# A change to a kernel

A Trainium2 kernel in Tile. Each change is traced through the code before it is run; then its result is given, and at the end why.

## The inputs

From the reference program:

~~~python
kernel_name = 'mk_adaln_d2_jaxref_r8_933ce2'
~~~

The reference program's inputs, by name, type and shape:

~~~text
L0_attn_hidden_states: float32 [1, 1024, 256]
L0_attn_q_a_w: float32 [192, 256]
L0_attn_q_a_ln_w: float32 [192]
L0_attn_q_b_w: float32 [3072, 192]
L0_attn_kv_a_w: float32 [1088, 256]
L0_attn_kv_a_ln_w: float32 [64]
L0_attn_kv_b_w: float32 [4096, 64]
L0_attn_o_w: float32 [256, 2048]
L0_attn_sp_q_w: float32 [256, 256]
L0_attn_sp_k_w: float32 [256, 256]
L0_attn_sp_v_w: float32 [256, 256]
L0_attn_sp_o_w: float32 [256, 256]
L0_attn_gate_w: float32 [2, 256]
L0_attn_gate_b: float32 [2]
L0_ffn_Wg: float32 [8, 256, 256]
L0_ffn_Wu: float32 [8, 256, 256]
L0_ffn_Wd: float32 [8, 256, 256]
L0_ffn_Wr: float32 [256, 8]
L0_ffn_temperature: float32 [1]
L0_c: float32 [1, 256]
L0_wmod: float32 [256, 1536]
L1_attn_Wq: float32 [256, 256]
L1_attn_bq: float32 [256]
L1_attn_Wk: float32 [256, 256]
L1_attn_bk: float32 [256]
L1_attn_Wv: float32 [256, 256]
L1_attn_bv: float32 [256]
L1_attn_Wo: float32 [256, 256]
L1_attn_bo: float32 [256]
L1_ffn_shared_w1: float32 [2, 256, 176]
L1_ffn_shared_b1: float32 [2, 176]
L1_ffn_shared_w2: float32 [2, 176, 256]
L1_ffn_shared_b2: float32 [2, 256]
L1_ffn_routed_w1: float32 [16, 256, 176]
L1_ffn_routed_b1: float32 [16, 176]
L1_ffn_routed_w2: float32 [16, 176, 256]
L1_ffn_routed_b2: float32 [16, 256]
L1_ffn_centroids: float32 [16, 256]
L1_ffn_bias: float32 [16]
L1_c: float32 [1, 256]
L1_wmod: float32 [256, 1536]
~~~

## The kernel

This version passes the check below. Parts that the changes do not touch are left out, as marked.

~~~python
from contextlib import ExitStack
import concourse.bass as bass
import concourse.tile as tile
from concourse import mybir
from concourse.masks import make_causal_mask, make_identity
from concourse._compat import with_exitstack
F32 = mybir.dt.float32
AF = mybir.ActivationFunctionType
ALU = mybir.AluOpType
AX = mybir.AxisListType
P = 128
T = 1024
NT = T // P
HID = 256
NH = 16
DN, DR, DV = 128, 64, 128
QR, KVR = 192, 64
PW = 32
NG = NH * PW // P
LN_EPS, RMS_EPS = 1e-5, 1e-6
NE0 = 8
NE1, TOPK1 = 16, 4
FF1 = 176
ZONE_LO, ZONE_HI, ZONE_C = 0.5 - 0.2876820724517809, 0.5, 0.36787944117144233
MASKED = -1e30
@with_exitstack
def adaln_two_layers(ctx: ExitStack, tc: tile.TileContext, a: dict, out: bass.AP):
    nc = tc.nc
    pool = lambda name, bufs=1, **kw: tc.tile_pool(name=name, bufs=bufs, **kw)
    base = ctx.enter_context(pool("base"))
    small = ctx.enter_context(pool("small", 4))
    tmp = ctx.enter_context(pool("tmp", 3))
    ew = ctx.enter_context(pool("ew", 3))
    psum = ctx.enter_context(pool("psum", 2, space=bass.MemoryType.PSUM))
    sc_tile = lambda: psum.tile([P, T], F32, tag="sc", name="sc")
    mm_tile = lambda: psum.tile([P, 512], F32, tag="mm", name="mm")
    av_tile = lambda: psum.tile([P, 512], F32, tag="av", name="av")
    turn = [0]
    def evacuate(dst, src):
        turn[0] ^= 1
        if turn[0]:
            nc.scalar.copy(dst, src)
        else:
            nc.vector.tensor_copy(dst, src)
    x = base.tile([P, NT, HID], F32, name="x")
    xv = a["x"].rearrange("o (t p) d -> p (o t) d", p=P)
    for i in range(2):
        nc.sync.dma_start(x[:, 4 * i : 4 * i + 4, :], xv[:, 4 * i : 4 * i + 4, :])
    cT = base.tile([P, 4], F32, name="cT")
    nc.sync.dma_start(cT[:, 0:2], a["c0"].rearrange("o (k p) -> p (o k)", p=P))
    nc.sync.dma_start(cT[:, 2:4], a["c1"].rearrange("o (k p) -> p (o k)", p=P))
    ident = base.tile([P, P], F32, name="ident")
    make_identity(nc, ident)
    cmask = base.tile([P, P], F32, name="cmask")
    make_causal_mask(nc, cmask, MASKED)
    ranks_first = {}
    for n in (NE0, NE1):
        low = base.tile([P, n, n], F32, tag=f"low{n}", name=f"low{n}")
        nc.gpsimd.memset(low, 1.0)
        nc.gpsimd.affine_select(
            out=low, in_=low, compare_op=ALU.is_ge, fill=0.0, base=-1,
            pattern=[[1, n], [-1, n]], channel_multiplier=0,
        )
        ranks_first[n] = low
    cs = base.tile([P, 4], F32, name="cs")
    nc.scalar.activation(cs, cT, AF.Silu)
    modT, gates_bc, shift_bc = [], [], None
    with pool("wmod", 2) as wmp:
        for l in range(2):
            wm = wmp.tile([P, 2, 6 * HID], F32, name="wm")
            nc.sync.dma_start(wm, a[f"wmod{l}"].rearrange("(k p) m -> p k m", p=P))
            crep = wmp.tile([P, 2, P], F32, name="crep")
            nc.vector.tensor_copy(crep, cs[:, 2 * l : 2 * l + 2].unsqueeze(2).to_broadcast([P, 2, P]))
            pm = mm_tile()
            for i in range(12):
                for k in range(2):
# ... lines 77 to 80 left out
            mt = base.tile([P, 12], F32, tag=f"modT{l}", name=f"modT{l}")
# ... lines 82 to 92 left out
            g = wmp.tile([P, 512], F32, name="g")
            nc.vector.tensor_copy(g, pg)
            sign = wmp.tile([P, 512], F32, name="sign")
            nc.vector.tensor_scalar(sign, g, 0.0, 2.0, ALU.is_ge, ALU.mult)
            nc.vector.tensor_scalar_add(sign, sign, -1.0)
            mag = wmp.tile([P, 512], F32, name="mag")
            nc.vector.scalar_tensor_tensor(mag, g, -1.0, g, ALU.mult, ALU.max)
            gb = base.tile([P, 512], F32, tag=f"gbc{l}", name=f"gbc{l}")
            nc.vector.scalar_tensor_tensor(gb, mag, 0.25, sign, ALU.max, ALU.mult)
            gates_bc.append(gb)
            if l == 1:
# ... lines 104 to 108 left out
                shift_bc = base.tile([P, 512], F32, name="shift_bc")
                nc.vector.tensor_copy(shift_bc[:, :HID], pb[:, :HID])
                nc.vector.tensor_scalar_add(shift_bc[:, HID:], pb[:, HID:], 1.0)
    hT = base.tile([P, 2, T], F32, name="hT")
    def layernorm(l, which, keep=None):
        mt = modT[l]
        s0 = 6 * which
        for i in range(2):
            st = small.tile([P, 4, 6], F32, name="st")
            mv = small.tile([P, 4, 2], F32, name="mv")
            for t in range(4):
                nc.vector.bn_stats(st[:, t, :], x[:, 4 * i + t, :])
                nc.vector.bn_aggr(mv[:, t, :], st[:, t, :])
            rs = small.tile([P, 4], F32, name="rs")
            nc.vector.tensor_scalar_add(rs, mv[:, :, 1], LN_EPS)
            sd = small.tile([P, 4], F32, name="sd")
            nc.scalar.activation(sd, rs, AF.Sqrt)
            rstd = small.tile([P, 4], F32, name="rstd")
            nc.vector.reciprocal(rstd, sd)
            pts = [mm_tile() for _ in range(2)]
            for t in range(4):
                tt = 4 * i + t
                n = tmp.tile([P, HID], F32, name="n") if keep is None else keep[:, tt, :]
                nc.vector.tensor_scalar(
                    n, x[:, tt, :], mv[:, t, 0:1], rstd[:, t : t + 1], ALU.subtract, ALU.mult
                )
                if keep is not None:
                    nc.vector.tensor_mul(n, n, shift_bc[:, HID:])
                    nc.vector.tensor_add(n, n, shift_bc[:, :HID])
                for k in range(2):
                    nc.tensor.transpose(pts[k][:, t * P : (t + 1) * P], n[:, k * P : (k + 1) * P], ident)
            for k in range(2):
                dst = hT[:, k, i * 512 : (i + 1) * 512]
                if keep is None:
                    nc.scalar.activation(
                        dst, pts[k], AF.Identity,
                        bias=mt[:, s0 + k : s0 + k + 1], scale=mt[:, s0 + 2 + k : s0 + 3 + k],
                    )
                else:
                    evacuate(dst, pts[k])
    def softmax_transposed(pp, sc, nk, pt, qi):
        nmax = small.tile([P, 1], F32, name="nmax")
        nc.vector.tensor_reduce(nmax, sc[:, :nk], AX.X, ALU.max, negate=True)
        pr = pp.tile([P, T], F32, name="pr")
        ssum = small.tile([P, 1], F32, name="ssum")
        nc.scalar.activation(pr[:, :nk], sc[:, :nk], AF.Exp, bias=nmax, accum_out=ssum)
        rsum = small.tile([P, 1], F32, name="rsum")
        nc.vector.reciprocal(rsum, ssum)
        nc.vector.tensor_scalar_mul(pr[:, :nk], pr[:, :nk], rsum)
        for k0 in range(0, nk // P, 4):
            n = min(4, nk // P - k0)
            ptp = mm_tile()
            for i in range(n):
                nc.tensor.transpose(
                    ptp[:, i * P : (i + 1) * P], pr[:, (k0 + i) * P : (k0 + i + 1) * P], ident
                )
            evacuate(
                pt[:, k0 : k0 + n, qi * P : (qi + 1) * P],
                ptp[:, : n * P].rearrange("p (k q) -> p k q", q=P),
            )
    def small_projections(wp, qkv, ws, scale_q):
        wt = []
        for name in ws:
            w = wp.tile([P, 2, 512], F32, tag=name, name=name)
            nc.sync.dma_start(w, a[name].rearrange("(k p) m -> p k m", p=P))
            wt.append(w)
        qT = qkv.tile([P, NG, T], F32, name="qT")
        kT = qkv.tile([P, NG, T], F32, name="kT")
        v = qkv.tile([P, NT, 512], F32, name="v")
        for dst, w, put in ((qT, wt[0], scale_q[0]), (kT, wt[1], scale_q[1])):
            for g in range(NG):
                for i in range(2):
                    ps = mm_tile()
                    for k in range(2):
                        nc.tensor.matmul(
                            ps, w[:, k, g * P : (g + 1) * P], hT[:, k, i * 512 : (i + 1) * 512],
                            start=(k == 0), stop=(k == 1),
                        )
                    put(dst[:, g, i * 512 : (i + 1) * 512], ps, g)
        for t in range(NT):
            ps = mm_tile()
            for k in range(2):
                nc.tensor.matmul(
                    ps, hT[:, k, t * P : (t + 1) * P], wt[2][:, k, :], start=(k == 0), stop=(k == 1)
                )
            evacuate(v[:, t, :], ps)
        return qT, kT, v
    def small_attention(pp, ptp, qT, kT, v, ctxT, kd, causal, bv=None):
        for g in range(NG):
            for qg in range(2):
                av = av_tile()
                for j in range(4):
                    rows = slice(PW * j, PW * j + kd)
                    pt = ptp.tile([P, NT, 512], F32, name="pt")
                    for qi in range(4):
                        qt = 4 * qg + qi
                        nk = (qt + 1) * P if causal else T
                        sc = sc_tile()
                        for c0 in range(0, nk, 512):
                            c1 = min(nk, c0 + 512)
                            nc.tensor.matmul(
                                sc[:, c0:c1], qT[rows, g, qt * P : (qt + 1) * P], kT[rows, g, c0:c1],
                                start=True, stop=True,
                            )
                        if causal:
                            diag = sc[:, qt * P : (qt + 1) * P]
                            nc.vector.tensor_add(diag, diag, cmask)
                        softmax_transposed(pp, sc, nk, pt, qi)
                    nkc = 4 * qg + 4 if causal else NT
                    h = 4 * g + j
                    for kc in range(nkc):
                        q0 = max(0, kc - 4 * qg) * P if causal else 0
                        nc.tensor.matmul(
                            av[PW * j : PW * (j + 1), q0:], v[:, kc, h * PW : (h + 1) * PW], pt[:, kc, q0:],
                            start=(kc == 0), stop=(kc == nkc - 1),
                        )
                dst = ctxT[:, g, qg * 512 : (qg + 1) * 512]
                if bv is None:
                    evacuate(dst, av)
                else:
                    nc.vector.tensor_scalar_add(dst, av, bv[:, g : g + 1])
    layernorm(0, 0)
    acc = base.tile([P, NT, HID], F32, name="acc")
    with pool("l0a") as l0, pool("pp", 2) as pp, pool("pt", 2) as ptpool:
        wA = l0.tile([P, 2, QR + KVR + 2], F32, name="wA")
        nc.sync.dma_start(wA, a["wA"].rearrange("(k p) m -> p k m", p=P))
        lnw = l0.tile([P, 2], F32, name="lnw")
        nc.sync.dma_start(lnw, a["lnw"].rearrange("(k p) -> p k", p=P))
        gate_b = l0.tile([P, 2], F32, name="gate_b")
        nc.sync.dma_start(gate_b, a["gate_b"].partition_broadcast(P))
        q0T = l0.tile([P, T], F32, name="q0T")
        mixT = l0.tile([P, T], F32, name="mixT")
        lg = l0.tile([P, NT, 2], F32, name="lg")
        gsm = l0.tile([P, NT, 2], F32, name="gsm")
        with pool("lowrank") as lr:
            qa = lr.tile([P, NT, QR + KVR], F32, name="qa")
            sq = lr.tile([P, NT, 2], F32, name="sq")
            junk = lr.tile([P, QR], F32, name="junk")
            for t in range(NT):
                ps = mm_tile()
                for k in range(2):
                    nc.tensor.matmul(
                        ps[:, : QR + KVR + 2], hT[:, k, t * P : (t + 1) * P], wA[:, k, :],
                        start=(k == 0), stop=(k == 1),
                    )
# ... lines 254 to 259 left out
            sd = lr.tile([P, NT, 2], F32, name="sdq")
            nc.scalar.activation(sd, sq, AF.Sqrt)
            rn = lr.tile([P, NT, 2], F32, name="rn")
            nc.vector.reciprocal(rn, sd)
            for i in range(2):
                pts = [mm_tile() for _ in range(2)]
                for j in range(4):
                    t = 4 * i + j
                    nc.vector.tensor_scalar_mul(qa[:, t, :QR], qa[:, t, :QR], rn[:, t, 0:1])
                    nc.vector.tensor_scalar_mul(qa[:, t, QR:], qa[:, t, QR:], rn[:, t, 1:2])
                    for k in range(2):
                        nc.tensor.transpose(
                            pts[k][:, j * P : (j + 1) * P], qa[:, t, k * P : (k + 1) * P], ident
                        )
                for k, dst in enumerate((q0T, mixT)):
                    nc.scalar.activation(
                        dst[:, i * 512 : (i + 1) * 512], pts[k], AF.Copy, scale=lnw[:, k : k + 1]
                    )
            gm = lr.tile([P, NT], F32, name="gm")
            nc.vector.tensor_reduce(gm, lg, AX.X, ALU.max)
            nc.vector.tensor_sub(lg, lg, gm.unsqueeze(2).to_broadcast([P, NT, 2]))
            nc.scalar.activation(gsm, lg, AF.Exp)
            gs = lr.tile([P, NT], F32, name="gs")
            nc.vector.tensor_reduce(gs, gsm, AX.X, ALU.add)
            nc.vector.reciprocal(gs, gs)
            nc.vector.tensor_mul(gsm, gsm, gs.unsqueeze(2).to_broadcast([P, NT, 2]))
        with pool("pat") as pat:
            wo = pat.tile([P, NG, HID], F32, name="wo")
            put_q = lambda dst, ps, g: nc.scalar.mul(dst, ps, 0.25)
            put_k = lambda dst, ps, g: nc.vector.tensor_copy(dst, ps)
            qT, kT, v = small_projections(pat, pat, ("sp_q", "sp_k", "sp_v"), (put_q, put_k))
            nc.sync.dma_start(wo, a["sp_o"].rearrange("(g p) m -> p g m", p=P))
            ctxT = pat.tile([P, NG, T], F32, name="ctxT")
            small_attention(pp, ptpool, qT, kT, v, ctxT, 16, False)
            for t in range(NT):
                ps = mm_tile()
                for g in range(NG):
                    nc.tensor.matmul(
                        ps[:, :HID], ctxT[:, g, t * P : (t + 1) * P], wo[:, g, :],
                        start=(g == 0), stop=(g == NG - 1),
                    )
                nc.vector.tensor_scalar_mul(acc[:, t, :], ps[:, :HID], gsm[:, t, 1:2])
        with pool("mla") as ml, pool("mla2", 2) as m2:
            cos = ml.tile([P, T], F32, name="cos")
            nc.sync.dma_start(cos, a["cos"])
            sin = ml.tile([P, T], F32, name="sin")
            nc.sync.dma_start(sin, a["sin"])
            scale = (DN + DR) ** -0.5
            def rope(dst, ps, i, mul):
                cols = slice(i * 512, (i + 1) * 512)
                t1 = m2.tile([P, 512], F32, name="t1")
                t2 = m2.tile([P, 512], F32, name="t2")
                nc.vector.scalar_tensor_tensor(t1, ps, mul, cos[:, cols], ALU.mult, ALU.mult)
                for s in range(4):
                    src, to = slice(32 * s, 32 * s + 32), slice(32 * (s ^ 1), 32 * (s ^ 1) + 32)
                    nc.vector.scalar_tensor_tensor(
                        t2[to, :], ps[src, :], mul, sin[src, cols], ALU.mult, ALU.mult
                    )
                nc.vector.tensor_add(dst[:, cols], t1, t2)
            for pr_i in range(NH // 2):
                wq = m2.tile([P, 384], F32, name="wq")
                nc.sync.dma_start(wq, a["q_b"][pr_i, 0:P, :])
                wmix = m2.tile([P, 512], F32, name="wmix")
                nc.sync.dma_start(wmix[0:64, 0:384], a["q_b"][pr_i, P:QR, :])
                nc.sync.dma_start(wmix[64:128, :], a["kv_b"][pr_i])
                wk = m2.tile([P, 2, P], F32, name="wk")
                nc.sync.dma_start(
                    wk, a["k_pe"][:, pr_i * P : (pr_i + 1) * P].rearrange("(k p) m -> p k m", p=P)
                )
                wo = m2.tile([P, 2, HID], F32, name="wo2")
# ... lines 330 to 332 left out
                qn = [m2.tile([P, T], F32, tag=f"qn{j}", name=f"qn{j}", bufs=1) for j in range(2)]
                kn = [m2.tile([P, T], F32, tag=f"kn{j}", name=f"kn{j}", bufs=1) for j in range(2)]
                qpe = m2.tile([P, T], F32, name="qpe")
                kpe = m2.tile([P, T], F32, name="kpe")
                vv = m2.tile([P, NT, 2 * DV], F32, name="vv")
# ... lines 338 to 364 left out
                for qg in range(2):
                    cx = m2.tile([P, 2, 512], F32, name="cx")
                    for j in range(2):
                        pe = slice(64 * j, 64 * j + 64)
                        pt = ptpool.tile([P, NT, 512], F32, name="pt")
# ... lines 370 to 386 left out
                    for qi in range(4):
# ... lines 388 to 396 left out
                        )
    def residual(gate):
        for t in range(NT):
            nc.vector.tensor_mul(acc[:, t, :], acc[:, t, :], gate)
            nc.vector.tensor_add(x[:, t, :], x[:, t, :], acc[:, t, :])
    residual(gates_bc[0][:, :HID])
    def by_expert(ap, n):
        return ap.unsqueeze(2).to_broadcast([P, NT, n])
    def top_mask(rt, s, n, k):
        sj = s.unsqueeze(2).to_broadcast([P, NT, n, n])
        se = s.unsqueeze(3).to_broadcast([P, NT, n, n])
        gt = rt.tile([P, NT, n, n], F32, name="gt")
        eq = rt.tile([P, NT, n, n], F32, name="eq")
# ... lines 410 to 413 left out
        mask = rt.tile([P, NT, n], F32, name="mask")
# ... lines 415 to 417 left out
    def normalize(rt, w, n):
        s = rt.tile([P, NT], F32, name="wsum_n")
        nc.vector.tensor_reduce(s, w, AX.X, ALU.add)
        nc.vector.tensor_scalar_max(s, s, 1e-8)
        nc.vector.reciprocal(s, s)
        nc.vector.tensor_mul(w, w, by_expert(s, n))
    def router_sigmoid(rt, w, n, neg):
        ps = mm_tile()
# ... lines 426 to 431 left out
        sg = rt.tile([P, NT, n], F32, name="sigm")
# ... lines 433 to 439 left out
    with pool("l0f") as rt, pool("l0f2", 2) as f2:
        wr = rt.tile([P, 2, NE0], F32, name="wr")
        nc.sync.dma_start(wr, a["wr"].rearrange("(k p) e -> p k e", p=P))
        tmpr = rt.tile([P, 1], F32, name="tmpr")
# ... lines 444 to 448 left out
        zone = rt.tile(shape, F32, name="zone")
        nc.vector.tensor_scalar(zone, inh, ZONE_LO, None, ALU.is_ge)
        nc.vector.scalar_tensor_tensor(zone, inh, ZONE_HI, zone, ALU.is_le, ALU.mult)
        dist = rt.tile(shape, F32, name="dist")
        nc.vector.tensor_scalar_add(dist, inh, -ZONE_C)
        nc.vector.scalar_tensor_tensor(dist, dist, -1.0, dist, ALU.mult, ALU.max)
        wts = rt.tile(shape, F32, name="wts")
        nc.scalar.activation(wts, dist, AF.Exp, scale=-1.0 / 0.1)
        fb = rt.tile(shape, F32, name="fb")
        nc.scalar.activation(fb, dist, AF.Exp, scale=-1.0 / 0.3)
        nc.vector.tensor_mul(wts, wts, zone)
        none = rt.tile([P, NT], F32, name="none")
        nc.vector.tensor_reduce(none, wts, AX.X, ALU.add)
        nc.vector.tensor_scalar(none, none, 1e-8, None, ALU.is_lt)
        some = rt.tile([P, NT], F32, name="some")
# ... lines 464 to 471 left out
        for e in range(NE0):
            w = ew.tile([P, 3, 2, HID], F32, tag="ew", name="w")
            for i, name in enumerate(("wg", "wu", "wd")):
                nc.sync.dma_start(w[:, i], a[name][e].rearrange("(k p) f -> p k f", p=P))
            he = f2.tile([P, 2, T], F32, name="he")
            for f in range(2):
                for i in range(2):
                    cols = slice(i * 512, (i + 1) * 512)
                    gu = sc_tile()
                    for s in range(2):
                        for k in range(2):
                            nc.tensor.matmul(
                                gu[:, s * 512 : (s + 1) * 512], w[:, s, k, f * P : (f + 1) * P], hT[:, k, cols],
                                start=(k == 0), stop=(k == 1),
                            )
                    sg = tmp.tile([P, 512], F32, name="sg")
                    nc.scalar.activation(sg, gu[:, :512], AF.Silu)
                    nc.vector.tensor_mul(he[:, f, cols], gu[:, 512:], sg)
            for t in range(NT):
                ps = mm_tile() if t % 2 else av_tile()
                for f in range(2):
                    nc.tensor.matmul(
# ... lines 494 to 496 left out
                if e == 0:
                    nc.vector.tensor_scalar_mul(acc[:, t, :], ps[:, :HID], wts[:, t, 0:1])
                else:
                    nc.vector.scalar_tensor_tensor(
                        acc[:, t, :], ps[:, :HID], wts[:, t, e : e + 1], acc[:, t, :], ALU.mult, ALU.add
                    )
    residual(gates_bc[0][:, HID:])
    layernorm(1, 0)
    with pool("l1a") as l1, pool("pp1", 2) as pp, pool("pt1", 2) as ptpool:
        bias = l1.tile([P, 3, NG], F32, name="bias")
        nc.sync.dma_start(bias, a["l1_bias"].rearrange("b (g p) -> p b g", p=P))
        def put_q(dst, ps, g):
            nc.vector.tensor_scalar(dst, ps, bias[:, 0, g : g + 1], 0.25, ALU.add, ALU.mult)
        def put_k(dst, ps, g):
            nc.scalar.activation(dst, ps, AF.Identity, bias=bias[:, 1, g : g + 1])
        qT, kT, v = small_projections(l1, l1, ("l1_q", "l1_k", "l1_v"), (put_q, put_k))
        wo = l1.tile([P, NG, HID], F32, name="wo")
        nc.sync.dma_start(wo, a["l1_o"].rearrange("(g p) m -> p g m", p=P))
        alibi = a["alibi"].rearrange("(g j) t -> j g t", j=4)
        for j in range(4):
            nc.sync.dma_start(kT[PW * j + 16 : PW * j + 17, :, :], alibi[j : j + 1])
        ctxT = l1.tile([P, NG, T], F32, name="ctxT")
        small_attention(pp, ptpool, qT, kT, v, ctxT, 17, True, bv=bias[:, 2, :])
        for t in range(NT):
            ps = mm_tile()
            for g in range(NG):
                nc.tensor.matmul(
                    ps[:, :HID], ctxT[:, g, t * P : (t + 1) * P], wo[:, g, :],
                    start=(g == 0), stop=(g == NG - 1),
                )
            at = tmp.tile([P, HID], F32, name="at")
            nc.vector.tensor_mul(at, ps[:, :HID], gates_bc[1][:, :HID])
            nc.vector.tensor_add(x[:, t, :], x[:, t, :], at)
    layernorm(1, 1, keep=acc)
    with pool("l1f") as rt, pool("l1f2", 2) as f2:
        wr = rt.tile([P, 2, NE1], F32, name="wr")
        nc.sync.dma_start(wr, a["centroids"].rearrange("(k p) e -> p k e", p=P))
        rb = rt.tile([P, NE1], F32, name="rb")
        nc.sync.dma_start(rb, a["route_bias"].partition_broadcast(P))
        b1 = rt.tile([P, 9, 3], F32, name="b1")
        nc.sync.dma_start(b1, a["moe_b1"].rearrange("n c p -> p n c"))
        shape = [P, NT, NE1]
        gat = router_sigmoid(rt, wr, NE1, -1.0)
        nc.vector.tensor_add(gat, gat, rb.unsqueeze(1).to_broadcast(shape))
        mask = top_mask(rt, gat, NE1, TOPK1)
        nc.vector.tensor_mul(gat, gat, mask)
        normalize(rt, gat, NE1)
        rem = FF1 - P + 1
        for n in range(9):
            w = ew.tile([P, 3 * 2 * HID], F32, tag="ew", name="w")
            w1 = w[:, :768].rearrange("p (k m) -> p k m", k=2)
            w2 = w[:, 768:].rearrange("p (c m) -> p c m", c=3)
            nc.sync.dma_start(w1, a["moe_w1"][n].rearrange("(k p) m -> p k m", p=P))
            nc.sync.dma_start(w2, a["moe_w2"][n].rearrange("(c p) m -> p c m", p=P))
            he = f2.tile([P, 3, T], F32, name="he1")
            for c in range(3):
                ps = sc_tile()
                for k in range(2):
                    for i in range(2):
# ... lines 556 to 563 left out
            for t in range(NT):
# ... lines 565 to 573 left out
                for s in range(2):
# ... lines 575 to 579 left out
                    nc.vector.scalar_tensor_tensor(
                        acc[:, t, :], ps[:, :HID], gat[:, t, e : e + 1], acc[:, t, :], ALU.mult, ALU.add
                    )
        ov = out.rearrange("o (t p) d -> p (o t) d", p=P)
        for t in range(NT):
            nc.vector.tensor_mul(acc[:, t, :], acc[:, t, :], gates_bc[1][:, HID:])
            nc.vector.tensor_add(x[:, t, :], x[:, t, :], acc[:, t, :])
            if t % 2:
                nc.sync.dma_start(ov[:, t - 1 : t + 1, :], x[:, t - 1 : t + 1, :])
def _tables(np):
    f = np.float32
    inv = (f(1.0) / f(10000.0) ** (np.arange(0, DR, 2, dtype=f) / f(DR))).astype(f)
    ang = np.outer(np.arange(T, dtype=f), inv).astype(f)
    cos, sin = np.cos(ang).astype(f).T, np.sin(ang).astype(f).T
    start = 2.0 ** -(2.0 ** -(np.log2(NH) - 3))
    slopes = np.array([start * start**i for i in range(NH)], f)
    alibi = slopes[:, None] * (np.arange(T, dtype=f) - f(T - 1))[None, :]
    return np.tile(cos, (4, 1)), np.concatenate([sin, -sin, sin, -sin]), alibi.astype(f)
def _laid_out(np, d):
    c = np.ascontiguousarray
    def heads(w):
        w = w.reshape(w.shape[0], NH, 16)
        return c(np.concatenate([w, np.zeros_like(w)], 2).reshape(w.shape[0], NH * PW))
    def head_rows(w, row=None):
        o = np.zeros((NH, PW, HID), np.float32)
        o[:, :16] = w.reshape(NH, 16, HID)
        if row is not None:
            o[0, 16] = row
        return o.reshape(NH * PW, HID)
    def head_vector(b, behind=0.0, first=0.0):
        o = np.zeros((NH, PW), np.float32)
        o[:, :16] = b.reshape(NH, 16)
        o[:, 16] = behind
        if first:
            o[0, 16] = first
        return o.reshape(NH * PW)
    kv_a = d["L0_attn_kv_a_w"]
    q_b = d["L0_attn_q_b_w"].T.reshape(QR, NH // 2, 2, DN + DR)
    kv_b = d["L0_attn_kv_b_w"].T.reshape(KVR, NH // 2, 2, DN + DV)
    def pairs(w):
        k, n = w.shape[:2]
        w = np.concatenate([w[..., :128].reshape(k, n, -1), w[..., 128:].reshape(k, n, -1)], 2)
        return c(w.transpose(1, 0, 2))
    w1 = np.concatenate([d["L1_ffn_shared_w1"], d["L1_ffn_routed_w1"]])
    b1 = np.concatenate([d["L1_ffn_shared_b1"], d["L1_ffn_routed_b1"]])
    w2 = np.concatenate([d["L1_ffn_shared_w2"], d["L1_ffn_routed_w2"]])
    b2 = np.concatenate([d["L1_ffn_shared_b2"], d["L1_ffn_routed_b2"]])
    mw1 = np.zeros((9, HID, 3 * P), np.float32)
    mb1 = np.zeros((9, 3, P), np.float32)
    mw2 = np.zeros((9, 3 * P, HID), np.float32)
    n = FF1 - P
    for s in range(2):
        at = 2 * P + 64 * s
        mw1[:, :, s * P : (s + 1) * P] = w1[s::2, :, :P]
        mw1[:, :, at : at + n] = w1[s::2, :, P:]
        mb1[:, s] = b1[s::2, :P]
        mb1[:, 2, 64 * s : 64 * s + n] = b1[s::2, P:]
        mb1[:, 2, 64 * s + n] = 1.0
        mw2[:, s * P : (s + 1) * P] = w2[s::2, :P]
        mw2[:, at : at + n] = w2[s::2, P:]
        mw2[:, at + n] = b2[s::2]
    cos, sin, alibi = _tables(np)
    return {
        "x": d["L0_attn_hidden_states"],
        "c0": d["L0_c"],
        "c1": d["L1_c"],
        "wmod0": d["L0_wmod"],
        "wmod1": d["L1_wmod"],
        "wA": c(np.concatenate([d["L0_attn_q_a_w"], kv_a[:KVR], d["L0_attn_gate_w"]]).T),
        "lnw": np.concatenate([d["L0_attn_q_a_ln_w"], d["L0_attn_kv_a_ln_w"]]),
        "gate_b": d["L0_attn_gate_b"],
        "sp_q": heads(d["L0_attn_sp_q_w"].T),
        "sp_k": heads(d["L0_attn_sp_k_w"].T),
        "sp_v": heads(d["L0_attn_sp_v_w"].T),
        "sp_o": head_rows(d["L0_attn_sp_o_w"].T),
        "q_b": pairs(q_b),
        "kv_b": pairs(kv_b),
        "k_pe": c(kv_a[KVR:].T),
# ... lines 658 to 664 left out
        "temperature": d["L0_ffn_temperature"],
        "l1_q": heads(d["L1_attn_Wq"]),
        "l1_k": heads(d["L1_attn_Wk"]),
        "l1_v": heads(d["L1_attn_Wv"]),
        "l1_o": head_rows(d["L1_attn_Wo"], d["L1_attn_bo"]),
        "l1_bias": np.stack([
            head_vector(d["L1_attn_bq"], behind=4.0),
            head_vector(d["L1_attn_bk"]),
            head_vector(d["L1_attn_bv"], first=1.0),
        ]),
        "alibi": alibi,
        "moe_w1": mw1,
        "moe_b1": mb1,
        "moe_w2": mw2,
# ... lines 679 to 681 left out
def kernel(**inputs):
    import numpy as np
    import concourse.bacc as bacc
    from concourse.bass_utils import run_bass_kernel_spmd as run
    nc = bacc.Bacc("TRN2", target_bir_lowering=False, num_devices=1)
    laid = _laid_out(np, {k: np.asarray(v) for k, v in inputs.items()})
    arrays, aps = {}, {}
    for name, v in laid.items():
        v = np.ascontiguousarray(v)
        arrays[f"in_{name}_dram"] = v
        aps[name] = nc.dram_tensor(
            f"in_{name}_dram", v.shape, mybir.dt.from_np(v.dtype), kind="ExternalInput"
        ).ap()
    out = nc.dram_tensor("out_0_dram", (1, T, HID), F32, kind="ExternalOutput").ap()
    with tile.TileContext(nc) as tc:
        adaln_two_layers(tc, aps, out)
    r = run(nc, [arrays], core_ids=[0])
    return r.results[0]["out_0_dram"]
~~~

## The check

Each version is built for the chip and then run in the instruction-level simulator with its race detector on. The run must end, and the outputs must be finite and agree with the reference within bounds. A version can fail by a data race, a semaphore race, a deadlock, NaN or inf, wrong values, a read of memory that it has not written, or a refusal by the build. The simulator fills memory that was never written with NaN and refuses most reads of bytes that still belong to an earlier tile. Tile gives a tile its slot at its first write; tiles of one tag take their slots in the order in which the code first writes them, while other ready work may be reordered; a deadlock over slots is found when the kernel is built.

## Change 1, to the kernel above

~~~diff
--- before.py
+++ after.py
@@ -5,6 +5,7 @@
 from concourse.masks import make_causal_mask, make_identity
 from concourse._compat import with_exitstack
 F32 = mybir.dt.float32
+BF16 = mybir.dt.bfloat16
 AF = mybir.ActivationFunctionType
 ALU = mybir.AluOpType
 AX = mybir.AxisListType
@@ -33,8 +34,8 @@
     ew = ctx.enter_context(pool("ew", 3))
     psum = ctx.enter_context(pool("psum", 2, space=bass.MemoryType.PSUM))
     sc_tile = lambda: psum.tile([P, T], F32, tag="sc", name="sc")
-    mm_tile = lambda: psum.tile([P, 512], F32, tag="mm", name="mm")
-    av_tile = lambda: psum.tile([P, 512], F32, tag="av", name="av")
+    mm_tile = lambda: psum.tile([P, 512], F32, tag="mm", name="mm", bufs=3)
+    av_tile = lambda: psum.tile([P, 512], F32, tag="av", name="av", bufs=1)
     turn = [0]
     def evacuate(dst, src):
         turn[0] ^= 1
@@ -51,8 +52,19 @@
     nc.sync.dma_start(cT[:, 2:4], a["c1"].rearrange("o (k p) -> p (o k)", p=P))
     ident = base.tile([P, P], F32, name="ident")
     make_identity(nc, ident)
+    ident16 = base.tile([P, P], BF16, name="ident16")
+    nc.vector.tensor_copy(ident16, ident)
     cmask = base.tile([P, P], F32, name="cmask")
     make_causal_mask(nc, cmask, MASKED)
+    mask_q = base.tile([P, P], BF16, name="mask_q")
+    nc.vector.tensor_copy(mask_q, cmask)
+    nc.gpsimd.memset(cmask, 0.0)
+    nc.gpsimd.affine_select(
+        out=cmask, in_=cmask, compare_op=ALU.is_ge, fill=MASKED, base=0,
+        pattern=[[1, P]], channel_multiplier=-1,
+    )
+    mask_k = base.tile([P, P], BF16, name="mask_k")
+    nc.vector.tensor_copy(mask_k, cmask)
     ranks_first = {}
     for n in (NE0, NE1):
         low = base.tile([P, n, n], F32, tag=f"low{n}", name=f"low{n}")
@@ -166,16 +178,18 @@
                 pt[:, k0 : k0 + n, qi * P : (qi + 1) * P],
                 ptp[:, : n * P].rearrange("p (k q) -> p k q", q=P),
             )
-    def small_projections(wp, qkv, ws, scale_q):
+    def small_projections(wp, qkv, ws, put_q, put_k):
         wt = []
-        for name in ws:
-            w = wp.tile([P, 2, 512], F32, tag=name, name=name)
+        for name, m in zip(ws, (512, 512, HID)):
+            w = wp.tile([P, 2, m], F32, tag=name, name=name)
             nc.sync.dma_start(w, a[name].rearrange("(k p) m -> p k m", p=P))
             wt.append(w)
         qT = qkv.tile([P, NG, T], F32, name="qT")
         kT = qkv.tile([P, NG, T], F32, name="kT")
-        v = qkv.tile([P, NT, 512], F32, name="v")
-        for dst, w, put in ((qT, wt[0], scale_q[0]), (kT, wt[1], scale_q[1])):
+        v = qkv.tile([P, NT, NH, PW], F32, name="v")
+        nc.gpsimd.memset(v[:, :, :, 16:], 0.0)
+        nc.gpsimd.memset(v[:, :, :, 16:17], 1.0)
+        for dst, w, put in ((qT, wt[0], put_q), (kT, wt[1], put_k)):
             for g in range(NG):
                 for i in range(2):
                     ps = mm_tile()
@@ -189,47 +203,178 @@
             ps = mm_tile()
             for k in range(2):
                 nc.tensor.matmul(
-                    ps, hT[:, k, t * P : (t + 1) * P], wt[2][:, k, :], start=(k == 0), stop=(k == 1)
-                )
-            evacuate(v[:, t, :], ps)
+                    ps[:, :HID], hT[:, k, t * P : (t + 1) * P], wt[2][:, k, :], start=(k == 0), stop=(k == 1)
+                )
+            evacuate(v[:, t, :, :16], ps[:, :HID].rearrange("p (h d) -> p h d", d=16))
         return qT, kT, v
-    def small_attention(pp, ptp, qT, kT, v, ctxT, kd, causal, bv=None):
-        for g in range(NG):
-            for qg in range(2):
-                av = av_tile()
-                for j in range(4):
-                    rows = slice(PW * j, PW * j + kd)
-                    pt = ptp.tile([P, NT, 512], F32, name="pt")
-                    for qi in range(4):
-                        qt = 4 * qg + qi
-                        nk = (qt + 1) * P if causal else T
-                        sc = sc_tile()
-                        for c0 in range(0, nk, 512):
-                            c1 = min(nk, c0 + 512)
-                            nc.tensor.matmul(
-                                sc[:, c0:c1], qT[rows, g, qt * P : (qt + 1) * P], kT[rows, g, c0:c1],
-                                start=True, stop=True,
-                            )
-                        if causal:
-                            diag = sc[:, qt * P : (qt + 1) * P]
-                            nc.vector.tensor_add(diag, diag, cmask)
-                        softmax_transposed(pp, sc, nk, pt, qi)
-                    nkc = 4 * qg + 4 if causal else NT
-                    h = 4 * g + j
-                    for kc in range(nkc):
-                        q0 = max(0, kc - 4 * qg) * P if causal else 0
-                        nc.tensor.matmul(
-                            av[PW * j : PW * (j + 1), q0:], v[:, kc, h * PW : (h + 1) * PW], pt[:, kc, q0:],
-                            start=(kc == 0), stop=(kc == nkc - 1),
-                        )
-                dst = ctxT[:, g, qg * 512 : (qg + 1) * 512]
+    def small_attention(sp, qT, kT, v, nrm, causal):
+        rows = [slice(PW * j, PW * j + 18) for j in range(4)]
+        nmp = []
+        for i in range(2):
+            z = sp.tile([P, 4, 4, PW], F32, tag=f"nmp{i}", name="nmp", bufs=1)
+            nc.gpsimd.memset(z, 0.0)
+            nmp.append(z)
+        units = [(half, g) for half in range(2) for g in range(NG)]
+        state = {}
+        def first_items(u):
+            half, g = units[u]
+            items = []
+            for qi in range(4):
+                qt = 4 * half + qi
+                nk = (qt + 1) * P if causal else T
+                for c0 in range(0, nk, 512):
+                    items.append((qi, c0 // 512, min(nk, c0 + 512) - c0, causal and c0 + 512 >= nk))
+            return items
+        def first_pair(u, item, pair):
+            half, g = units[u]
+            qi, c, n, diag = item
+            qt = 4 * half + qi
+            if "mx" not in state.setdefault(u, {}):
+                state[u]["mx"] = sp.tile([P, 4, 2, 4], F32, name="mx", bufs=2)
+                if causal and half == 0:
+                    nc.gpsimd.memset(state[u]["mx"][:, :, 1, :], MASKED)
+            mx = state[u]["mx"]
+            sc = sc_tile().rearrange("p (j k) -> p j k", j=2)
+            for i in range(2):
+                r = rows[2 * pair + i]
+                nc.tensor.matmul(
+                    sc[:, i, :n], qT[r, g, qt * P : (qt + 1) * P], kT[r, g, c * 512 : c * 512 + n],
+                    start=True, stop=not diag,
+                )
+            for i in range(2 * diag):
+                nc.tensor.matmul(sc[:, i, n - P : n], ident16, mask_q, start=False, stop=True)
+            nc.vector.tensor_reduce(mx[:, qi, c, 2 * pair : 2 * pair + 2], sc[:, :, :n], AX.X, ALU.max)
+        def put_maximum(u):
+            half, g = units[u]
+            z = nmp[u % 2]
+            nc.vector.tensor_reduce(
+                z[:, :, :, 17], state[u]["mx"].rearrange("p q c j -> p q j c"), AX.X, ALU.max, negate=True
+            )
+            ps = mm_tile()
+            for qi in range(4):
+                nc.tensor.transpose(
+                    ps[:, qi * P : (qi + 1) * P], z[:, qi, :, :].rearrange("p j d -> p (j d)"), ident
+                )
+            q2 = sp.tile([P, 512], F32, name="q2", bufs=2)
+            nc.vector.tensor_add(q2, qT[:, g, half * 512 : (half + 1) * 512], ps)
+            state[u]["q2"] = q2
+        def second_pair(u, kc, pair, pt, q0):
+            half, g = units[u]
+            diag = causal and kc >= 4 * half
+            tiles = []
+            for j in (2 * pair, 2 * pair + 1):
+                r = rows[j]
+                ps = mm_tile()
+                nc.tensor.matmul(
+                    ps[:, q0:], kT[r, g, kc * P : (kc + 1) * P], state[u]["q2"][r, q0:],
+                    start=True, stop=not diag,
+                )
+                tiles.append(ps)
+            for ps in tiles if diag else []:
+                nc.tensor.matmul(ps[:, q0 : q0 + P], ident16, mask_k, start=False, stop=True)
+            for i, ps in enumerate(tiles):
+                nc.scalar.activation(pt[:, 2 * pair + i, q0:], ps[:, q0:], AF.Exp)
+        def over_v(u, kc, last, pt, q0):
+            half, g = units[u]
+            if kc == 0:
+                state[u]["av"] = av_tile()
+            av = state[u]["av"]
+            for j in range(4):
+                nc.tensor.matmul(
+                    av[PW * j : PW * (j + 1), q0:], v[:, kc, 4 * g + j, :], pt[:, j, q0:],
+                    start=(kc == 0), stop=last,
+                )
+        def finish_a(u):
+            cu = sp.tile([P, 512], F32, name="cu", bufs=2)
+            evacuate(cu, state[u]["av"])
+            state[u]["cu"] = cu
+        def finish_b(u):
+            half, g = units[u]
+            ps = mm_tile()
+            for qi in range(4):
+                nc.tensor.transpose(ps[:, qi * P : (qi + 1) * P], state[u]["cu"][:, qi * P : (qi + 1) * P], ident)
+            by = ps.rearrange("p (q j d) -> p q j d", q=4, d=PW)
+            rs = sp.tile([P, 4, 4], F32, name="rs", bufs=2)
+            nc.vector.reciprocal(rs, by[:, :, :, 16])
+            nc.vector.tensor_mul(
+                nrm[:, 4 * half : 4 * half + 4, 4 * g : 4 * g + 4, :],
+                by[:, :, :, :16], rs.unsqueeze(3).to_broadcast([P, 4, 4, 16]),
+            )
+            del state[u]
+        steps = []
+        for u, (half, g) in enumerate(units):
+            nkc = 4 * half + 4 if causal else NT
+            for kc in range(nkc):
+                steps.append((u, kc, kc == nkc - 1, max(0, kc - 4 * half) * P if causal else 0, nkc))
+        late, pts = [], {}
+        def after(i, fn, *args):
+            late.append((i, fn, args))
+        def run_late(i):
+            for x in [x for x in late if x[0] <= i]:
+                late.remove(x)
+                x[1](*x[2])
+        lag = 2
+        with tc.manual_schedule(engines={mybir.EngineType.PE}):
+            for item in first_items(0):
+                for pair in range(2):
+                    first_pair(0, item, pair)
+            todo = []
+            for i in range(len(steps) + lag):
+                run_late(i)
+                if i < len(steps):
+                    u, kc, last, q0, nkc = steps[i]
+                    if kc == 0:
+                        if u == 0:
+                            put_maximum(0)
+                        todo = first_items(u + 1) if u + 1 < len(units) else []
+                        share = -(-len(todo) // max(1, nkc - 1))
+                    now, todo = todo[:share], todo[share:]
+                    pt = sp.tile([P, 4, 512], F32, name="pt", bufs=4)
+                    pts[i] = pt
+                    for item in now:
+                        first_pair(u + 1, item, 0)
+                    second_pair(u, kc, 1, pt, q0)
+                if i >= lag:
+                    pu, pkc, plast, pq0, _ = steps[i - lag]
+                    over_v(pu, pkc, plast, pts.pop(i - lag), pq0)
+                    if plast:
+                        finish_a(pu)
+                        after(i + 2, finish_b, pu)
+                if i < len(steps):
+                    for item in now:
+                        first_pair(u + 1, item, 1)
+                    second_pair(u, kc, 0, pt, q0)
+                    if last and u + 1 < len(units):
+                        put_maximum(u + 1)
+            run_late(1 << 30)
+    def small_output(sp, nrm, wo, put, bv=None, bo=None):
+        cT = sp.tile([P, 2, T], F32, name="ctxT", bufs=1)
+        for i in range(2):
+            for k in range(2):
+                ps = mm_tile()
+                for q in range(4):
+                    nc.tensor.transpose(
+                        ps[:, q * P : (q + 1) * P],
+                        nrm[:, 4 * i + q, 8 * k : 8 * k + 8, :].rearrange("p h d -> p (h d)"), ident,
+                    )
+                dst = cT[:, k, i * 512 : (i + 1) * 512]
                 if bv is None:
-                    evacuate(dst, av)
+                    evacuate(dst, ps)
                 else:
-                    nc.vector.tensor_scalar_add(dst, av, bv[:, g : g + 1])
+                    nc.scalar.activation(dst, ps, AF.Identity, bias=bv[:, k : k + 1])
+        for t in range(NT):
+            ps = mm_tile()
+            for k in range(2):
+                nc.tensor.matmul(
+                    ps[:, :HID], cT[:, k, t * P : (t + 1) * P], wo[:, k, :],
+                    start=(k == 0), stop=(k == 1 and bo is None),
+                )
+            if bo is not None:
+                nc.tensor.matmul(ps[:, :HID], bo[0], bo[1], start=False, stop=True)
+            put(t, ps[:, :HID])
     layernorm(0, 0)
     acc = base.tile([P, NT, HID], F32, name="acc")
-    with pool("l0a") as l0, pool("pp", 2) as pp, pool("pt", 2) as ptpool:
+    with pool("l0a") as l0:
         wA = l0.tile([P, 2, QR + KVR + 2], F32, name="wA")
         nc.sync.dma_start(wA, a["wA"].rearrange("(k p) m -> p k m", p=P))
         lnw = l0.tile([P, 2], F32, name="lnw")
@@ -284,22 +429,19 @@
             nc.vector.reciprocal(gs, gs)
             nc.vector.tensor_mul(gsm, gsm, gs.unsqueeze(2).to_broadcast([P, NT, 2]))
         with pool("pat") as pat:
-            wo = pat.tile([P, NG, HID], F32, name="wo")
+            wo = pat.tile([P, 2, HID], F32, name="wo")
+            kone = pat.tile([P, 1], F32, name="kone")
+            nc.sync.dma_start(kone, a["k_one"].rearrange("(p o) -> p o", o=1))
             put_q = lambda dst, ps, g: nc.scalar.mul(dst, ps, 0.25)
-            put_k = lambda dst, ps, g: nc.vector.tensor_copy(dst, ps)
-            qT, kT, v = small_projections(pat, pat, ("sp_q", "sp_k", "sp_v"), (put_q, put_k))
-            nc.sync.dma_start(wo, a["sp_o"].rearrange("(g p) m -> p g m", p=P))
-            ctxT = pat.tile([P, NG, T], F32, name="ctxT")
-            small_attention(pp, ptpool, qT, kT, v, ctxT, 16, False)
-            for t in range(NT):
-                ps = mm_tile()
-                for g in range(NG):
-                    nc.tensor.matmul(
-                        ps[:, :HID], ctxT[:, g, t * P : (t + 1) * P], wo[:, g, :],
-                        start=(g == 0), stop=(g == NG - 1),
-                    )
-                nc.vector.tensor_scalar_mul(acc[:, t, :], ps[:, :HID], gsm[:, t, 1:2])
-        with pool("mla") as ml, pool("mla2", 2) as m2:
+            put_k = lambda dst, ps, g: nc.vector.tensor_scalar_add(dst, ps, kone)
+            qT, kT, v = small_projections(pat, pat, ("sp_q", "sp_k", "sp_v"), put_q, put_k)
+            nc.sync.dma_start(wo, a["sp_o"].rearrange("(k p) m -> p k m", p=P))
+            nrm = pat.tile([P, NT, NH, 16], F32, name="nrm")
+            small_attention(pat, qT, kT, v, nrm, False)
+            small_output(
+                pat, nrm, wo, lambda t, ps: nc.vector.tensor_scalar_mul(acc[:, t, :], ps, gsm[:, t, 1:2])
+            )
+        with pool("mla") as ml, pool("mla2", 2) as m2, pool("pp", 2) as pp, pool("pt", 2) as ptpool:
             cos = ml.tile([P, T], F32, name="cos")
             nc.sync.dma_start(cos, a["cos"])
             sin = ml.tile([P, T], F32, name="sin")
@@ -502,31 +644,32 @@
                     )
     residual(gates_bc[0][:, HID:])
     layernorm(1, 0)
-    with pool("l1a") as l1, pool("pp1", 2) as pp, pool("pt1", 2) as ptpool:
-        bias = l1.tile([P, 3, NG], F32, name="bias")
+    with pool("l1a") as l1:
+        bias = l1.tile([P, 2, NG], F32, name="bias")
         nc.sync.dma_start(bias, a["l1_bias"].rearrange("b (g p) -> p b g", p=P))
+        bv = l1.tile([P, 2], F32, name="bv")
+        nc.sync.dma_start(bv, a["l1_bv"].rearrange("(k p) -> p k", p=P))
+        bo = l1.tile([1, HID], F32, name="bo")
+        nc.sync.dma_start(bo, a["l1_bo"].rearrange("(o m) -> o m", o=1))
+        ones = l1.tile([1, P], F32, name="ones")
+        nc.vector.memset(ones, 1.0)
         def put_q(dst, ps, g):
             nc.vector.tensor_scalar(dst, ps, bias[:, 0, g : g + 1], 0.25, ALU.add, ALU.mult)
         def put_k(dst, ps, g):
             nc.scalar.activation(dst, ps, AF.Identity, bias=bias[:, 1, g : g + 1])
-        qT, kT, v = small_projections(l1, l1, ("l1_q", "l1_k", "l1_v"), (put_q, put_k))
-        wo = l1.tile([P, NG, HID], F32, name="wo")
-        nc.sync.dma_start(wo, a["l1_o"].rearrange("(g p) m -> p g m", p=P))
+        qT, kT, v = small_projections(l1, l1, ("l1_q", "l1_k", "l1_v"), put_q, put_k)
+        wo = l1.tile([P, 2, HID], F32, name="wo")
+        nc.sync.dma_start(wo, a["l1_o"].rearrange("(k p) m -> p k m", p=P))
         alibi = a["alibi"].rearrange("(g j) t -> j g t", j=4)
         for j in range(4):
             nc.sync.dma_start(kT[PW * j + 16 : PW * j + 17, :, :], alibi[j : j + 1])
-        ctxT = l1.tile([P, NG, T], F32, name="ctxT")
-        small_attention(pp, ptpool, qT, kT, v, ctxT, 17, True, bv=bias[:, 2, :])
-        for t in range(NT):
-            ps = mm_tile()
-            for g in range(NG):
-                nc.tensor.matmul(
-                    ps[:, :HID], ctxT[:, g, t * P : (t + 1) * P], wo[:, g, :],
-                    start=(g == 0), stop=(g == NG - 1),
-                )
+        nrm = l1.tile([P, NT, NH, 16], F32, name="nrm")
+        small_attention(l1, qT, kT, v, nrm, True)
+        def put(t, ps):
             at = tmp.tile([P, HID], F32, name="at")
-            nc.vector.tensor_mul(at, ps[:, :HID], gates_bc[1][:, :HID])
+            nc.vector.tensor_mul(at, ps, gates_bc[1][:, :HID])
             nc.vector.tensor_add(x[:, t, :], x[:, t, :], at)
+        small_output(l1, nrm, wo, put, bv, (ones, bo))
     layernorm(1, 1, keep=acc)
     with pool("l1f") as rt, pool("l1f2", 2) as f2:
         wr = rt.tile([P, 2, NE1], F32, name="wr")
@@ -600,18 +743,11 @@
     def heads(w):
         w = w.reshape(w.shape[0], NH, 16)
         return c(np.concatenate([w, np.zeros_like(w)], 2).reshape(w.shape[0], NH * PW))
-    def head_rows(w, row=None):
-        o = np.zeros((NH, PW, HID), np.float32)
-        o[:, :16] = w.reshape(NH, 16, HID)
-        if row is not None:
-            o[0, 16] = row
-        return o.reshape(NH * PW, HID)
-    def head_vector(b, behind=0.0, first=0.0):
+    def head_vector(b, behind=0.0, last=0.0):
         o = np.zeros((NH, PW), np.float32)
         o[:, :16] = b.reshape(NH, 16)
         o[:, 16] = behind
-        if first:
-            o[0, 16] = first
+        o[:, 17] = last
         return o.reshape(NH * PW)
     kv_a = d["L0_attn_kv_a_w"]
     q_b = d["L0_attn_q_b_w"].T.reshape(QR, NH // 2, 2, DN + DR)
@@ -650,8 +786,9 @@
         "gate_b": d["L0_attn_gate_b"],
         "sp_q": heads(d["L0_attn_sp_q_w"].T),
         "sp_k": heads(d["L0_attn_sp_k_w"].T),
-        "sp_v": heads(d["L0_attn_sp_v_w"].T),
-        "sp_o": head_rows(d["L0_attn_sp_o_w"].T),
+        "sp_v": c(d["L0_attn_sp_v_w"].T),
+        "sp_o": c(d["L0_attn_sp_o_w"].T),
+        "k_one": head_vector(np.zeros(HID, np.float32), last=1.0)[:P],
         "q_b": pairs(q_b),
         "kv_b": pairs(kv_b),
         "k_pe": c(kv_a[KVR:].T),
@@ -665,13 +802,13 @@
         "temperature": d["L0_ffn_temperature"],
         "l1_q": heads(d["L1_attn_Wq"]),
         "l1_k": heads(d["L1_attn_Wk"]),
-        "l1_v": heads(d["L1_attn_Wv"]),
-        "l1_o": head_rows(d["L1_attn_Wo"], d["L1_attn_bo"]),
+        "l1_v": d["L1_attn_Wv"],
+        "l1_o": d["L1_attn_Wo"],
         "l1_bias": np.stack([
-            head_vector(d["L1_attn_bq"], behind=4.0),
-            head_vector(d["L1_attn_bk"]),
-            head_vector(d["L1_attn_bv"], first=1.0),
+            head_vector(d["L1_attn_bq"], behind=4.0), head_vector(d["L1_attn_bk"], last=1.0),
         ]),
+        "l1_bv": d["L1_attn_bv"],
+        "l1_bo": d["L1_attn_bo"],
         "alibi": alibi,
         "moe_w1": mw1,
         "moe_b1": mb1,
~~~

### Trace

1. The hunks, in order.
- `BF16` is added.
- PSUM: `mm` goes from 2 to 3 slots, `av` from 2 to 1.
- `ident16`, `mask_q` and `mask_k` are added as bf16 tiles; `cmask` is refilled.
- `small_projections`: v becomes `[P, NT, NH, PW]` with memset columns 16 and up; `sp_v` is 256 wide.
- `small_attention` is rewritten: maxima first, then transposed scores, exponentials, v products and a late normalization, with PE in `manual_schedule`.
- `small_output` is new.
- Layer 0 gets `kone`, and pools `pp`/`pt` move to the MLA block. Layer 1 gets `bv`, `bo` and `ones`.
- The host layouts `sp_v`, `sp_o`, `k_one`, `l1_*` change.

2. PSUM banks. `sc` is 1024 fp32, which is 2 banks, times 2 slots = 4; `mm` is 3 and `av` 1. The sum is 8, the count the Trainium skill gives. Could one `av` slot starve a user? The printed FFN takes one `av` at a time. The MLA users are in omitted lines and are not guessed at.

3. The masks. `mask_q` copies the old `cmask` (queries on partitions), then `memset` overwrites `cmask`; Tile tracks that write after read. The new select computes `i - p >= 0`, so query i keeps key p when i ≥ p, which suits keys on partitions. -1e30 fits bf16's exponent range, and `ident16` times it gives one finite term plus zeros. No inf arises.

4. First pass, causal, half 0, qi=0: nk=128, one item (0, 0, 128, True). Scores go to `sc[:, i, :128]` with `start=True`, i=0 in the first bank and i=1 in the second. The mask goes to `sc[:, i, 0:128]` with `start=False`. Half 1, qi=1: nk=768, items of n=512 without mask and n=256 with the mask at 128:256, keys 640..767, query tile 5. The reduce reads only `:n`, all written.

5. Do row tiles collide in a PSUM bank? The two heads of a pair sit in different row tiles but write different banks. The mask matmul uses all 128 rows, including the strip the score matmul used, in the same bank. The skill's collision concerns different row tiles of one tiling mode, and it says matmuls start and complete in program order. `second_pair` gives each head its own `mm` tile, and `over_v` uses four disjoint column quadrants. The suspicion closes.

6. Are all of `mx` written before `put_maximum` reads it? It reduces `"p q c j -> p q j c"` over c = 0, 1. Causal half 0 has only c=0, and `memset(state[u]["mx"][:, :, 1, :], MASKED)` fills the other. Half 1 has nk from 640 to 1024, so two chunks; non-causal always has two. Both pairs write j 0..3. Item shares: non-causal 8 items, nkc=8, share 2, finished by step 3. Causal u=3 to 4: 8 items, nkc=4, share 3: 3, 3, 2, finished by step 2. Every maximum precedes `put_maximum(u + 1)` on the last step.

7. Row 17. `z` is zeroed and only column 17 gets the negated maximum. Transposing `[q, (j d)]` places it on partition 32j+17, and `q2` adds it to qT. qT row 17 is zero: padded weights in layer 0, bias `last=0.0` in layer 1. kT row 17 is 1: `kone` has index 17 of each 32 in its first 128 values, and layer 1 uses `last=1.0`. The 18-row slices include it, so scores become q·k − max. Row 16 holds 4·0.25 = 1 against alibi, whose DMA touches only row 16.

8. Second pass, causal, half 1, kc=5: q0=128, scores fill `ps[:, 128:]`, the mask falls on 128:256, query tile 5, key tile 5. Exp writes `pt[:, j, 128:]`, and `over_v` reads exactly that range. kc=0 has q0=0 in both halves, so `start=True` initializes all columns of `av`; later narrower products accumulate. No unwritten `pt` byte is read.

9. Slots and waiting in fixed PE order. With lag 2, three `pt` tiles are live against four slots. A step takes two `mm` tiles, releases them by exp, then takes two more; `put_maximum` and `finish_b` take one each. Their releases (`q2`, `nrm`) need only earlier PE work. `av` for unit u+1 waits for `finish_a(u)`, whose evacuation needs only the prior `over_v`. For nkc=4, `finish_a(u)` runs at L+2 and `finish_b(u)` at L+4, by which time `finish_a(u+1)` has not run; two `cu` slots suffice. The last unit is flushed by `run_late(1 << 30)`. No cycle appears.

10. Normalization. v column 16 is memset to 1 and columns 17..31 to 0; evacuation writes only `:16`, so `av` row 32j+16 is the sum, at least about 1. `finish_b` transposes `cu`, takes `reciprocal` of column 16 and multiplies one PSUM input by one SBUF input, both `[P,4,4,16]`. `nrm` is filled for all 8 units before `small_output`.

11. `small_output`: chunk k holds heads 8k..8k+7 by 16, matching `"(k p)"` of `l1_bv` and of unpadded `l1_o`/`sp_o`. Adding bv after normalization equals the old column, which was also added to the normalized product. The bias product is `[1,128]` by `[1,256]`, accumulating with stop moved to it. `_laid_out` is partly omitted, but the changed entries are printed. GpSimd memsets touch only SBUF. SBUF in the `pat` pool totals near 120 KiB, with about 65 KiB elsewhere, below 208 KiB.

12. Forecast: no fault was found. The riskiest new access is the `mx` reduction in causal half 0, closed by the memset of chunk 1; next is the single `av` slot under fixed PE order, closed by `finish_a` depending only on earlier products. Residual doubt lies in the omitted `av` users and in `manual_schedule`. A pass is expected.

Verdict before the run: it passes the check (chance of passing: 82 in 100).

### Result

The version passed the check. It also gave the right result on a Trainium2 chip.

## Why change 1 passed

A near version produced NaN or inf:

~~~text
NonfiniteError: dt.float32@mm_8033_set:[[512, 128], [1, 512]]_acted has 12 nonfinite elements, 0.018310546875%
~~~

From that version to this one (the hunks that bear on the fault; 2 others are left out):

~~~diff
--- before.py
+++ after.py
@@ -52,6 +53,17 @@
     ident = base.tile([P, P], F32, name="ident")
     make_identity(nc, ident)
+    ident16 = base.tile([P, P], BF16, name="ident16")
+    nc.vector.tensor_copy(ident16, ident)
     cmask = base.tile([P, P], F32, name="cmask")
     make_causal_mask(nc, cmask, MASKED)
+    mask_q = base.tile([P, P], BF16, name="mask_q")
+    nc.vector.tensor_copy(mask_q, cmask)
+    nc.gpsimd.memset(cmask, 0.0)
+    nc.gpsimd.affine_select(
+        out=cmask, in_=cmask, compare_op=ALU.is_ge, fill=MASKED, base=0,
+        pattern=[[1, P]], channel_multiplier=-1,
+    )
+    mask_k = base.tile([P, P], BF16, name="mask_k")
+    nc.vector.tensor_copy(mask_k, cmask)
     ranks_first = {}
     for n in (NE0, NE1):
@@ -250,17 +261,18 @@
         def second_pair(u, kc, pair, pt, q0):
             half, g = units[u]
+            diag = causal and kc >= 4 * half
+            tiles = []
             for j in (2 * pair, 2 * pair + 1):
                 r = rows[j]
                 ps = mm_tile()
                 nc.tensor.matmul(
-                    ps[:, q0:], kT[r, g, kc * P : (kc + 1) * P], state[u]["q2"][r, q0:], start=True, stop=True
-                )
-                nc.scalar.activation(pt[:, j, q0:], ps[:, q0:], AF.Exp)
-            if causal and kc >= 4 * half:
-                d = pt[:, 2 * pair : 2 * pair + 2, q0 : q0 + P]
-                nc.gpsimd.affine_select(
-                    out=d, in_=d, compare_op=ALU.is_ge, fill=0.0, base=0,
-                    pattern=[[0, 2], [1, P]], channel_multiplier=-1,
-                )
+                    ps[:, q0:], kT[r, g, kc * P : (kc + 1) * P], state[u]["q2"][r, q0:],
+                    start=True, stop=not diag,
+                )
+                tiles.append(ps)
+            for ps in tiles if diag else []:
+                nc.tensor.matmul(ps[:, q0 : q0 + P], ident16, mask_k, start=False, stop=True)
+            for i, ps in enumerate(tiles):
+                nc.scalar.activation(pt[:, 2 * pair + i, q0:], ps[:, q0:], AF.Exp)
         def over_v(u, kc, last, pt, q0):
             half, g = units[u]
~~~

The easiest place to break is the exponential of diagonal blocks in `second_pair`. The subtracted maximum covers only causal keys, but the `kT` by `q2` product also scores later keys. Layer 1's ALiBi grows with key position: the largest slope is 2^-0.5, about 0.707, so a key 127 places ahead gains about 89.8, and fp32 exp overflows near 88.7. The slope and the distance come from the code, and 88.7 is the natural logarithm of the largest fp32 value; content scores shift the exact pairs.

`nc.tensor.matmul(ps[:, q0 : q0 + P], ident16, mask_k, start=False, stop=True)` adds -1e30 before `AF.Exp`, so masked entries become 0.

The near version ran `nc.scalar.activation(pt[:, j, q0:], ps[:, q0:], AF.Exp)` unmasked and only then filled zeros with `affine_select`. Its message names an `mm` tile of 128 by 512, `_acted`: 12 of 65536 elements, which is 0.0183%. Width 512 fits a block with `q0` = 0, likely the diagonal one of a low-index head. The rule that a nonfinite intermediate fails is the check's, shown by the message. On a chip the fill would likely have replaced those inf values; not run.

The trace in hindsight. The forecast was right. Step 8 comes nearest, placing the mask before the exp, but it asks only about unwritten bytes. Step 7's "scores become q·k − max" leaves unasked that future keys can exceed that max by about 89.8 plus content. Step 12's riskiest access, the `mx` reduction, is a genuine one and is closed by the memset, but it is not the place that broke the near version. Step 11's "about 65 KiB elsewhere" is low: counting every printed tag of `base`, `tmp`, `ew`, `small` and `l0a` gives about 74, so about 194 with `pat`, still under 208. The other counts recompute correctly. Steps 2 and 11 lean partly on left-out lines; the pass settles `av` users, `manual_schedule` and space.

To carry over. When exp is taken with a maximum that excludes masked keys, check that the mask is added before the exp, and bound the masked scores above that maximum, position bias included.
